# Graph convolution with layer norm, then capacity-limited top-1 mixture-of-experts feed-forward

A Trainium2 kernel in Tile, and a series of changes to it. Each change is traced through the code, then its result is given.

Edges are taken 128 at a time: gather fetches source rows by indirect DMA from the Pool queue, onehot builds a weighted one-hot matrix on VectorE, and product sums up to G = 15 of these products in PSUM. route scores chunks of up to eight 128-token tiles against eight experts, and put scatters each token's 514-float row into the DRAM tile buf, which has 16 pages of 128 rows per expert and two empty pages from row 16384 on. listing names pages that have filled; load reads them and the expert's weights on the SP queue, products and finish run the two-layer network, and send scatters the results to out. rest handles each expert's partly filled last page and up to LEFT = 24 full pages that remain. Dependencies tracked from the accesses to each tile order the queues, except where declare_no_dep removes an edge.

## The inputs

The reference program's inputs, by name, type and shape:

~~~text
x: float32 [12500, 256]
src: int32 [212500]
dst: int32 [212500]
edge_weight: float32 [212500]
L0_gnn_W: float32 [256, 256]
L0_gnn_b: float32 [256]
L0_ffn_gate_w: float32 [256, 8]
L0_ffn_gate_b: float32 [8]
L0_ffn_w1: float32 [8, 256, 1024]
L0_ffn_b1: float32 [8, 1024]
L0_ffn_w2: float32 [8, 1024, 256]
L0_ffn_b2: float32 [8, 256]
~~~

## The kernel

This version passes the check below. Parts that the changes do not touch are left out, as marked.

~~~python
from contextlib import ExitStack
import concourse.bass as bass
import concourse.tile as tile
from concourse import mybir
from concourse.bass import ds, ts
from concourse.masks import make_identity
from concourse._compat import with_exitstack
F32 = mybir.dt.float32
I32 = mybir.dt.int32
U8 = mybir.dt.uint8
AF = mybir.ActivationFunctionType
ALU = mybir.AluOpType
AX = mybir.AxisListType
PSUM = bass.MemoryType.PSUM
DRAM = bass.MemoryType.DRAM
P = 128
N = 12500
D = 256
E = 8
F = 1024
C = 1954
NE = 212500
J = 8
NG = (NE + P * J - 1) // (P * J)
CH = 8
EPS = 1e-5
FLT_MAX = 3.4028234663852886e38
SKIP = 1 << 20
FULL = N // P
TAIL = N - FULL * P
NT = FULL + 1
CHUNKS = [(t, CH, P) for t in range(0, 88, CH)] + [(88, 5, P), (93, 4, P), (FULL, 1, TAIL)]
LCH = [(t, min(CH, FULL - t), P) for t in range(0, FULL, CH)] + [(FULL, 1, TAIL)]
RW = 2 * D + 2
PE_ = (C + P - 1) // P
NP_ = E * PE_
FILL = float(1 << 20)
SLOTS = [(2, n) for n in (0, 3, 4, 4, 4, 4, 4, 4, 4, 2)] + [(1, n) for n in (10, 4, 3)]
assert len(SLOTS) == len(CHUNKS) - 1
LEFT = 24
LEAD = 16
AHEAD = 8
LOADED = 20
PACE = {1: 2.3, 2: 3.0}
RB = 5
RAW = RB * len(LCH)
KT = (NE + P - 1) // P
G = 15
GE = G * P
GROUPS = [(k, min(G, KT - k)) for k in range(0, KT, G)]
NGR = len(GROUPS)
PER = NE // N
MARGIN = 768
def groups_of(t):
    return range(max(0, (P * PER * t - MARGIN) // GE),
                 min(NGR - 1, (P * PER * (t + 1) + MARGIN - 1) // GE) + 1)
SLOPE = GE / PER
LOW = -(MARGIN - 1) / PER
HIGH = (GE + MARGIN) / PER
for _g in range(NGR):
    _t = [t for t in range(NT) if _g in groups_of(t)]
    assert P * _t[0] <= max(0, _g * SLOPE + LOW)
    assert P * (_t[-1] + 1) >= min(N, _g * SLOPE + HIGH)
@with_exitstack
def gnn_moe_kernel(ctx: ExitStack, tc: tile.TileContext, x, src, dst, ew, wT, gb, gate_w, gate_b,
                   w1, b1, w2, b2, out):
    nc = tc.nc
    consts = ctx.enter_context(tc.tile_pool(name="consts", bufs=1))
    dram = ctx.enter_context(tc.tile_pool(name="dram", bufs=1, space=DRAM))
    feat = dram.tile([N, D], F32, name="feat")
    buf = dram.tile([(NP_ + 2) * P, RW], F32, name="buf")
    ident = consts.tile([P, P], F32, name="ident")
    make_identity(nc, ident)
    ones = consts.tile([P, P], F32, name="ones")
    nc.vector.memset(ones, 1.0)
    cols = consts.tile([P, P], F32, name="cols")
    nc.gpsimd.iota(cols, pattern=[[1, P]], base=0, channel_multiplier=0,
                   allow_small_or_imprecise_dtypes=True)
    pcol = consts.tile([P, 1], F32, name="pcol")
    nc.gpsimd.iota(pcol, pattern=[[1, 1]], base=0, channel_multiplier=1,
                   allow_small_or_imprecise_dtypes=True)
    tokc = consts.tile([P, NT], F32, name="tokc")
    nc.gpsimd.iota(tokc, pattern=[[P, NT]], base=0, channel_multiplier=1,
                   allow_small_or_imprecise_dtypes=True)
    upto = consts.tile([P, P], F32, name="upto")
    nc.vector.tensor_scalar(upto, cols, pcol, None, op0=ALU.is_ge)
    before = consts.tile([P, P], F32, name="before")
    nc.vector.tensor_scalar(before, cols, pcol, None, op0=ALU.is_lt)
    mine = consts.tile([P, E], F32, name="mine")
    lo = consts.tile([P, E], F32, name="lo")
    nc.vector.tensor_scalar(mine, cols[:, :E], float(PE_), pcol, op0=ALU.mult, op1=ALU.is_le)
    nc.vector.tensor_scalar(lo, cols[:, :E], 1.0, float(PE_), op0=ALU.add, op1=ALU.mult)
    nc.vector.tensor_scalar(lo, lo, pcol, None, op0=ALU.is_gt)
    nc.vector.tensor_mul(mine, mine, lo)
    page_of = consts.tile([P, 2], F32, name="page_of")
    page0 = consts.tile([P, 1], F32, name="page0")
    tmp8 = consts.tile([P, E], F32, name="tmp8")
    nc.vector.tensor_mul(tmp8, mine, cols[:, :E])
    nc.vector.tensor_reduce(page_of[:, 1:2], tmp8, axis=AX.X, op=ALU.add)
    nc.vector.tensor_scalar(page_of[:, 0:1], pcol, float(P), -float(NP_ * P), op0=ALU.mult,
                            op1=ALU.add)
    nc.vector.tensor_scalar(page0, page_of[:, 1:2], -float(PE_), pcol, op0=ALU.mult, op1=ALU.add)
    nc.vector.tensor_scalar(page0, page0, float(P), None, op0=ALU.mult)
    even = consts.tile([P, 1], F32, name="even")
    nc.vector.tensor_reduce(even, ident.rearrange("p (q a) -> p a q", a=2)[:, 0, :], axis=AX.X,
                            op=ALU.add)
    pair_of = consts.tile([P, 2], F32, name="pair_of")
    nc.vector.tensor_scalar(pair_of, page_of, even, None, op0=ALU.mult)
    need = consts.tile([P, 1], F32, name="need")
    nc.vector.tensor_scalar(need, even, float(P), float(P), op0=ALU.mult, op1=ALU.add)
    n_bad = consts.tile([1, 1], I32, name="n_bad")
    gb_sb = consts.tile([P, D], F32, name="gb_sb")
    wT_sb = consts.tile([P, 2, D], F32, name="wT_sb")
    gw_sb = consts.tile([P, 2, E], F32, name="gw_sb")
    gateb_sb = consts.tile([P, E], F32, name="gateb_sb")
    keep = ctx.enter_context(tc.tile_pool(name="keep", bufs=1))
    run = keep.tile([P, E], F32, name="run")
    posted = keep.tile([P, 1], F32, name="posted")
    place_of = keep.tile([P, 1], F32, name="place_of")
    listed = keep.tile([P, 1], F32, name="listed")
    taken = keep.tile([P, 1], F32, name="taken")
    left_i = keep.tile([1, 1], I32, name="left_i")
    def load_rows(t, src_rows, t0, nt, rows, eng):
        eng.dma_start(t[:rows, :nt, :],
                      src_rows[t0 * P:t0 * P + nt * rows, :].rearrange("(j p) d -> p j d", p=rows))
    def store_rows(dst_rows, t, t0, nt, rows, eng):
        return eng.dma_start(
            dst_rows[t0 * P:t0 * P + nt * rows, :].rearrange("(j p) d -> p j d", p=rows),
            t[:rows, :nt, :])
    def ln_new(pool, n=CH):
        return pool.tile([P, n, 6], F32, name="bn"), pool.tile([P, n, 2], F32, name="mv")
    def ln_stats(ln, x_, j, rows):
        nc.vector.bn_stats(ln[0][:rows, j, :], x_)
        nc.vector.bn_aggr(ln[1][:rows, j, :], ln[0][:rows, j, :])
    def ln_root(pool, v, n, rows):
        s = pool.tile([P, n], F32, name="sd")
        nc.scalar.activation(s[:rows, :], v[:rows, :], AF.Sqrt)
        return s
    def ln_inverse(pool, v, s, n, rows):
        r = pool.tile([P, n], F32, name="rs")
        nc.vector.reciprocal(r[:rows, :], s[:rows, :])
        q = pool.tile([P, n], F32, name="rq")
        nc.vector.tensor_mul(q[:rows, :], r[:rows, :], r[:rows, :])
        nc.vector.tensor_mul(q[:rows, :], q[:rows, :], v[:rows, :])
        nc.vector.tensor_scalar(q[:rows, :], q[:rows, :], -0.5, 1.5, op0=ALU.mult, op1=ALU.add)
        nc.vector.tensor_mul(r[:rows, :], r[:rows, :], q[:rows, :])
        return r
    def ln_scale(pool, ln, nt, rows):
        v = pool.tile([P, nt], F32, name="ve")
        nc.vector.tensor_scalar_add(v[:rows, :], ln[1][:rows, :nt, 1], EPS)
        yield
        s = ln_root(pool, v, nt, rows)
        yield
        return ln_inverse(pool, v, s, nt, rows)
    def through(g):
        while True:
            try:
                next(g)
            except StopIteration as e:
                return e.value
    def ln_apply(xn, x_, ln, r, j, rows):
        nc.vector.tensor_scalar(xn, x_, ln[1][:rows, j, 0:1], r[:rows, j:j + 1], op0=ALU.subtract,
                                op1=ALU.mult)
    class Ffn:
        def __init__(self, p3, p4, ps_m, ps_t, ps_h, ps_y):
            self.p3, self.p4 = p3, p4
            self.ps_m, self.ps_t, self.ps_h, self.ps_y = ps_m, ps_t, ps_h, ps_y
            self.puts, self.sends, self.loads = [], [], []
            self.paired = False
            self.before = None
            nc.vector.memset(run, 0.0)
            nc.vector.memset(posted, 0.0)
            nc.vector.memset(place_of, -1.0)
            nc.vector.memset(listed, 0.0)
            nc.vector.memset(taken, 0.0)
        def fill(self):
            fill = self.p3.tile([P, RW], F32, name="fill", bufs=1)
            nc.vector.memset(fill, FILL)
            v = buf.rearrange("(a p) d -> p a d", p=P)
            for a in range(0, NP_ + 2, 10):
                n = min(10, NP_ + 2 - a)
                nc.sync.dma_start(v[:, a:a + n, :], fill[:, None, :].to_broadcast([P, n, RW]))
                yield
        def psum(self, name):
            return self.ps_m.tile([P, 512], F32, name="ms")
        def route(self, rt, ln, t0, nt, rows):
            p3 = self.p3
            xn = rt[:, :, 0:D]
            yield
            r = yield from ln_scale(p3, ln, nt, rows)
            o = store_rows(out, rt[:, :, D:2 * D], t0, nt, rows, nc.scalar)
            for i in self.sends:
                tc.declare_no_dep(o.ins, i.ins, reason="pages hold tokens of earlier chunks")
            lgs = p3.tile([P, CH, E], F32, name="lgs")
            for j in range(min(nt, 2)):
                ln_apply(xn[:rows, j, :], rt[:rows, j, D:2 * D], ln, r, j, rows)
                yield
            yield
            for j in range(nt):
                if j + 2 < nt:
                    ln_apply(xn[:rows, j + 2, :], rt[:rows, j + 2, D:2 * D], ln, r, j + 2, rows)
                pt = self.ps_t.tile([P, 512], F32, name="pT")
                for k in range(2):
                    nc.tensor.transpose(pt[:, k * P:k * P + rows], xn[:rows, j, k * P:(k + 1) * P],
                                        ident[:rows, :rows])
                xT = p3.tile([P, 2, P], F32, name="xT", bufs=3)
# ... lines 207 to 210 left out
                for k in range(2):
                    nc.tensor.matmul(pl[:rows, :], xT[:, k, :rows], gw_sb[:, k, :],
                                     start=(k == 0), stop=(k == 1))
                nc.vector.tensor_add(lgs[:rows, j, :], pl[:rows, :], gateb_sb[:rows, :])
            yield
            def small(name, last=E, dt=F32):
                t = p3.tile([P, CH, last], dt, name=name)
                return t[:rows, :nt, :]
            def along(t):
                return t.to_broadcast([rows, nt, E])
            def per_e(t):
                return t[:rows, None, :].to_broadcast([rows, nt, E])
            lg = lgs[:rows, :nt, :]
            mx = small("mx", 1)
            nc.vector.tensor_reduce(mx, lg, axis=AX.X, op=ALU.max)
            rank = small("rank")
            nc.vector.tensor_scalar(rank, per_e(cols[:, :E]), -1.0, float(E), op0=ALU.mult, op1=ALU.add)
            eq = small("eq")
            nc.vector.tensor_tensor(eq, lg, along(mx), op=ALU.is_equal)
            nc.vector.tensor_mul(eq, eq, rank)
            best = small("best", 1)
            nc.vector.tensor_reduce(best, eq, axis=AX.X, op=ALU.max)
            oh = small("oh")
            nc.vector.tensor_tensor(oh, rank, along(best), op=ALU.is_equal)
# ... lines 235 to 264 left out
            def put(j):
                s = nc.gpsimd.indirect_dma_start(
                    out=buf[:, :], out_offset=bass.IndirectOffsetOnAxis(ap=to[:, j, :], axis=0),
                    in_=rt[:rows, j, :], in_offset=None, bounds_check=NP_ * P - 1, oob_is_err=False)
                for i in self.puts:
                    if i is not self.before:
                        tc.declare_no_dep(s.ins, i.ins, reason="each token has a row of its own")
                for i in self.loads:
                    tc.declare_no_dep(s.ins, i.ins, reason="pages that are read are full")
                self.puts.append(s)
                self.before = s
            self.put = [(put, j) for j in range(nt)]
        def split(self):
            back = self.p3.tile([P, 1], F32, name="back")
            nc.vector.tensor_tensor(back, place_of, taken, op=ALU.is_ge)
            nc.vector.tensor_sub(posted, posted, back)
            nc.vector.tensor_copy(listed, taken)
        def listing(self, of, n, count=False):
            p3 = self.p3
            if of == 1 and self.paired:
                self.split()
            self.paired = of == 2
            c8 = p3.tile([P, E], F32, name="c8")
            nc.vector.tensor_mul(c8, run, mine)
            c = p3.tile([P, 1], F32, name="c1")
            nc.vector.tensor_reduce(c, c8, axis=AX.X, op=ALU.add)
            nc.vector.tensor_scalar(c, c, float(C), page0, op0=ALU.min, op1=ALU.subtract)
            new = p3.tile([P, 1], F32, name="new")
            nc.vector.tensor_scalar(new, c, need if of == 2 else float(P), None, op0=ALU.is_ge)
            nc.vector.tensor_tensor(new, new, posted, op=ALU.is_gt)
            nc.vector.tensor_add(posted, posted, new)
            one = new
            if of == 2:
                one = p3.tile([P, 1], F32, name="one")
                nc.vector.tensor_mul(one, new, even)
            yield
            yield
            pn = self.psum("pn")
            nc.tensor.matmul(pn[:, 0:1], upto, one, start=True, stop=True)
            nc.tensor.matmul(pn[:, 1:2], ones, one, start=True, stop=True)
            at = p3.tile([P, 1], F32, name="at")
            nc.vector.tensor_scalar(at, pn[:, 0:1], listed, place_of, op0=ALU.add, op1=ALU.subtract)
            nc.vector.tensor_scalar(at, at, -1.0, new, op0=ALU.add, op1=ALU.mult)
            nc.vector.tensor_add(place_of, place_of, at)
            nc.vector.tensor_add(listed, listed, pn[:, 1:2])
            oh = p3.tile([P, 32], F32, name="ohp")
            nc.vector.tensor_scalar(oh[:, :n], cols[:, :n], taken, place_of, op0=ALU.add,
                                    op1=ALU.is_equal)
            yield
            yield
            pi = self.psum("pi")
            for i in range(2):
                nc.tensor.matmul(pi[0:1, i * 32:i * 32 + n],
                                 (page_of if of == 1 else pair_of)[:, i:i + 1], oh[:, :n],
                                 start=True, stop=True)
            li = p3.tile([1, 2, 32], I32, name="li", bufs=3)
            nc.vector.tensor_scalar(li[:, 0, :n], pi[0:1, 0:n], float(NP_ * P), None, op0=ALU.add)
            nc.vector.tensor_copy(li[:, 1, :n], pi[0:1, 32:32 + n])
            if count:
                nc.vector.tensor_sub(left_i, listed[0:1, :], taken[0:1, :])
            nc.vector.tensor_scalar(taken, taken, float(n), listed, op0=ALU.add, op1=ALU.min)
            self.li = li
        def last(self):
            p3 = self.p3
            c8 = p3.tile([P, E], F32, name="c8")
            nc.vector.tensor_mul(c8, run, mine)
            c = p3.tile([P, 1], F32, name="c1")
            nc.vector.tensor_reduce(c, c8, axis=AX.X, op=ALU.add)
            nc.vector.tensor_scalar(c, c, float(C), page0, op0=ALU.min, op1=ALU.subtract)
            some = p3.tile([P, 1], F32, name="some")
            nc.vector.tensor_scalar(some, c, 1.0, None, op0=ALU.is_ge)
            nc.vector.scalar_tensor_tensor(some, c, float(P), some, op0=ALU.is_lt, op1=ALU.mult)
            nc.vector.tensor_scalar(c8, mine, some, None, op0=ALU.mult)
            pi = self.psum("pi")
            nc.tensor.matmul(pi[0:1, :E], page_of[:, 0:1], c8, start=True, stop=True)
            lp = p3.tile([1, E], I32, name="lp", bufs=1)
            nc.vector.tensor_scalar(lp, pi[0:1, :E], float(NP_ * P), None, op0=ALU.add)
            return lp
        def load(self, of, li, i, e=None):
            p4 = self.p4
            at = li[0:1, 0, i:i + 1] if e is None else li[0:1, e:e + 1]
            row = nc.values_load(at, engines=[mybir.EngineType.SP], min_val=0, max_val=NP_ * P,
                                 skip_runtime_bounds_check_because="a page, or the empty one")
            if e is None:
                e = nc.values_load(li[0:1, 1, i:i + 1], engines=[mybir.EngineType.SP], min_val=0,
                                   max_val=E - 1,
                                   skip_runtime_bounds_check_because="an expert")
            pg = p4.tile([P, 2, RW], F32, name="pg")
            self.loads.append(nc.sync.dma_start(
                pg[:, :of, :], buf[ds(row, of * P), :].rearrange("(a p) d -> p a d", p=P)))
            return (of, pg) + self.weights(e)
        def weights(self, e):
            p4 = self.p4
            b1_sb = p4.tile([P, F // P], F32, name="b1_sb", bufs=3)
            nc.sync.dma_start(b1_sb, b1[:, ds(e, 1), :].rearrange("p a f -> p (a f)"))
            b2_sb = p4.tile([P, D], F32, name="b2_sb", bufs=3)
            nc.sync.dma_start(b2_sb, b2[ds(e, 1), :].rearrange("a d -> (a d)").partition_broadcast(P))
            w1_sb = p4.tile([P, 2, F], F32, name="w1_sb", bufs=3)
            nc.sync.dma_start(w1_sb, w1[ds(e, 1)].rearrange("a (k p) f -> p (a k) f", p=P))
            w2_sb = p4.tile([P, F // P, D], F32, name="w2_sb", bufs=3)
            nc.sync.dma_start(w2_sb, w2[ds(e, 1)].rearrange("a (f p) d -> p (a f) d", p=P))
            return w1_sb, w2_sb, b1_sb, b2_sb
        def turn(self, of, pg):
            n = of * P
            pt = self.ps_t.tile([P, 512], F32, name="pT")
            for k in range(2):
                for a in range(of):
                    nc.tensor.transpose(pt[:, k * n + a * P:k * n + (a + 1) * P],
                                        pg[:, a, k * P:(k + 1) * P], ident)
            xT = self.p4.tile([P, 4 * P], F32, name="gT")
            nc.scalar.copy(xT[:, :2 * n], pt[:, :2 * n])
            return xT
        def products(self, of, pg, w1_sb, w2_sb, b1_sb, b2_sb, xT, between=None):
            p4, n = self.p4, of * P
            hT = p4.tile([P, F // P, 2 * P], F32, name="hT", bufs=1)
            per = 512 // n
            for f0 in range(0, F // P, per):
                ph = self.ps_h.tile([P, 512], F32, name="ph")
                for f in range(f0, f0 + per):
                    c = (f - f0) * n
                    for k in range(2):
                        nc.tensor.matmul(ph[:, c:c + n], w1_sb[:, k, f * P:(f + 1) * P],
                                         xT[:, k * n:(k + 1) * n], start=(k == 0), stop=(k == 1))
                for f in range(f0, f0 + per):
                    c = (f - f0) * n
                    nc.scalar.activation(hT[:, f, :n], ph[:, c:c + n], AF.Relu, bias=b1_sb[:, f:f + 1])
                yield 1
            if between:
                between()
            py = self.ps_y.tile([P, 2, D], F32, name="py")
            for a in range(of):
                for f in range(F // P):
                    nc.tensor.matmul(py[:, a, :], hT[:, f, a * P:(a + 1) * P], w2_sb[:, f, :],
                                     start=(f == 0), stop=(f == F // P - 1))
                    if f == 3 or f == 7 and a < of - 1:
                        yield 1
            self.out = self.finish(of, pg, py, b2_sb)
        def finish(self, of, pg, py, b2_sb):
            p4 = self.p4
            y = p4.tile([P, 2, D], F32, name="y", bufs=1)
            yv = y[:, :of, :]
            nc.vector.tensor_add(yv, py[:, :of, :], b2_sb[:, None, :].to_broadcast([P, of, D]))
            yield 1
            for a in range(of):
                nc.scalar.activation(y[:, a, :], y[:, a, :], AF.Copy, scale=pg[:, a, 2 * D:2 * D + 1])
            yield 1
            fin = p4.tile([P, 2, D], U8, name="fin")
            nc.vector.tensor_scalar(fin[:, :of, :], yv, 0.0, 0.0, op0=ALU.mult, op1=ALU.is_equal)
            hi = p4.tile([P, 2, D], F32, name="hi", bufs=1)
            nc.vector.tensor_scalar(hi[:, :of, :], yv, FLT_MAX, 1e4, op0=ALU.is_gt, op1=ALU.mult)
            z = p4.tile([P, 2, D], F32, name="z")
            zv = z[:, :of, :]
            nc.vector.tensor_scalar(zv, yv, -FLT_MAX, -1e4, op0=ALU.is_lt, op1=ALU.mult)
            yield 1
            nc.vector.tensor_add(zv, zv, hi[:, :of, :])
            nc.vector.copy_predicated(zv, fin[:, :of, :], yv)
            nc.vector.tensor_add(zv, zv, pg[:, :of, D:2 * D])
            to = p4.tile([P, 2, 1], I32, name="tok")
            nc.vector.tensor_copy(to[:, :of, :], pg[:, :of, 2 * D + 1:RW])
            def send(a):
                s = nc.gpsimd.indirect_dma_start(
                    out=out[:, :], out_offset=bass.IndirectOffsetOnAxis(ap=to[:, a, :], axis=0),
                    in_=z[:, a, :], in_offset=None, bounds_check=N - 1, oob_is_err=False)
                for o in self.sends:
                    if o is not self.before:
                        tc.declare_no_dep(s.ins, o.ins, reason="each token is in one page")
                self.sends.append(s)
                self.before = s
# ... lines 433 to 436 left out
                yield 1
        def page(self, of, li, i):
            got = self.load(of, li, i)
            through(self.products(*got, self.turn(*got[:2])))
            through(self.out)
        def rest(self):
            lp = self.last()
            got, turned = {}, {}
            for e in range(2):
                got[e] = self.load(1, lp, 0, e)
            through(self.listing(1, LEFT, count=True))
            turned[0] = self.turn(*got[0][:2])
            for e in range(E):
                if e + 2 < E:
                    got[e + 2] = self.load(1, lp, 0, e + 2)
                def between():
                    if e + 1 < E:
                        turned[e + 1] = self.turn(*got[e + 1][:2])
                through(self.products(*got[e], turned[e], between))
                through(self.out)
            left = nc.values_load(left_i, min_val=0, max_val=LEFT,
                                  skip_runtime_bounds_check_because="a count of pages")
            with tc.If(left > 0):
                self.sends, self.before = [], None
                for i in range(4):
                    self.page(1, self.li, i)
                with tc.If(left > 4):
                    self.sends = []
                    for i in range(4, LEFT):
                        self.page(1, self.li, i)
    with tc.tile_pool(name="edges", bufs=1) as edges:
        src_i = edges.tile([P, NG * J], I32, name="src_i")
        w_sb = edges.tile([P, NG * J], F32, name="w_sb")
        rel = edges.tile([P, NG * J], F32, name="rel")
        win = edges.tile([P, NGR], F32, name="win")
        with tc.tile_pool(name="p2", bufs=32) as p2, tc.tile_pool(name="p2h", bufs=12) as p2h, \
                tc.tile_pool(name="p2o", bufs=2) as p2o, tc.tile_pool(name="p3", bufs=2) as p3, \
                tc.tile_pool(name="p4", bufs=2) as p4, tc.tile_pool(
                    name="ps_e", bufs=2, space=PSUM) as ps_e, tc.tile_pool(
                        name="ps_m", bufs=2, space=PSUM) as ps_m, tc.tile_pool(
                            name="ps_t", bufs=1, space=PSUM) as ps_t, tc.tile_pool(
                                name="ps_h", bufs=2, space=PSUM) as ps_h, tc.tile_pool(
                                    name="ps_y", bufs=1, space=PSUM) as ps_y, tc.manual_schedule():
            ffn = Ffn(p3, p4, ps_m, ps_t, ps_h, ps_y)
            sums, ms, hs = {}, {}, {}
            pool_q, pages = [], []
            def gather(k):
                m = p2.tile([P, D], F32, name="m")
                nc.gpsimd.indirect_dma_start(
                    out=m, out_offset=None, in_=x[:, :] if k < RAW else feat[:, :],
                    in_offset=bass.IndirectOffsetOnAxis(ap=src_i[:, k:k + 1], axis=0))
                ffn.before = None
                ms[k] = m
            def onehot(k):
                h = p2h.tile([P, P], F32, name="h")
                nc.vector.tensor_scalar(h, cols, rel[:, k:k + 1], w_sb[:, k:k + 1], op0=ALU.is_equal,
                                        op1=ALU.mult)
                hs[k] = h
            def product(k):
                j = k % G
                if j == 0:
                    product.pw = ps_e.tile([P, D], F32, name="pw")
                last = j == GROUPS[k // G][1] - 1
                nc.tensor.matmul(product.pw, hs.pop(k), ms.pop(k), start=(j == 0), stop=last)
                if last:
                    ws = p2o.tile([P, D], F32, name="ws", bufs=6)
                    nc.scalar.copy(ws, product.pw)
                    sums[k // G] = ws
            def nodes():
                xs, shifts = [], {}
                def shift(t):
                    for g in groups_of(t) if t < NT else ():
                        s = p2o.tile([P, P], F32, name="s", bufs=8)
                        nc.vector.tensor_scalar(s, cols, float(P * t), win[:, g:g + 1], op0=ALU.add,
                                                op1=ALU.is_equal)
                        shifts[t, g] = s
                for c, (t0, nt, rows) in enumerate(CHUNKS):
                    rt = p3.tile([P, CH, RW], F32, name="rt")
                    ln = ln_new(p3)
                    for t in range(t0, t0 + nt):
                        for i in range(len(xs), min(t + 3, NT)):
                            x_ = p3.tile([P, D], F32, name="xt", bufs=4)
# ... lines 519 to 528 left out
                        aT = p2o.tile([P, 2 * P], F32, name="aT")
# ... lines 530 to 571 left out
            dst_i = p3.tile([P, NG * J], I32, name="dst_i", tag="rt")
            dst_f = p3.tile([P, NG * J], F32, name="dst_f", tag="rt")
            base = p3.tile([P, NGR], F32, name="base", bufs=1)
            def minus(t, of):
                a = KT // G * G
                nc.vector.tensor_sub(t[:, :a].rearrange("p (g j) -> p g j", j=G),
                                     dst_f[:, :a].rearrange("p (g j) -> p g j", j=G),
                                     of[:, :KT // G, None].to_broadcast([P, KT // G, G]))
                if a < KT:
                    nc.vector.tensor_sub(t[:, a:KT], dst_f[:, a:KT],
                                         of[:, KT // G:KT // G + 1].to_broadcast([P, KT - a]))
            def places():
                nc.vector.tensor_copy(dst_f, dst_i)
                pb = ffn.psum("pb")[:, :NGR]
                nc.tensor.matmul(pb, ones[0:1, :], dst_f[0:1, 0:KT:G], start=True, stop=True)
                nc.scalar.copy(base, pb)
                minus(rel, base)
                nc.vector.tensor_scalar(win, base, pcol, None, op0=ALU.add)
            def check():
                line = p3.tile([P, NGR], F32, name="line", bufs=1)
                nc.vector.tensor_scalar(line, cols[:, :NGR], SLOPE, None, op0=ALU.mult)
                off = p4.tile([P, NG * J], F32, name="off", tag="w1_sb", bufs=3)
                minus(off, line)
                yield
                good = p4.tile([P, NG * J], F32, name="good", tag="w2_sb", bufs=3)
# ... lines 597 to 603 left out
                cnt = p3.tile([P, 1], F32, name="cnt", bufs=1)
# ... lines 605 to 609 left out
            B = CH + RB
            def table():
# ... lines 612 to 614 left out
                for i in range(n + 3):
                    if i < n:
                        t0, nt, rows = LCH[i]
                        xts[i] = p4.tile([P, CH, D], F32, name="xt", tag="w1_sb", bufs=3)
# ... lines 619 to 626 left out
                    if 0 <= i - 1 < n:
                        batch[i - 1] = p3.tile([P, 2, RB], F32, name="sums", bufs=3)
                        for j in range(RB):
                            junk = p3.tile([P, D], F32, name="junk", bufs=1)
                            nc.scalar.activation(junk, ms[(i - 1) * RB + j], AF.Identity,
                                                 accum_out=batch[i - 1][:, 0, j:j + 1])
                    if 0 <= i - 2 < n:
                        sq[i - 2] = p3.tile([P, RB], F32, name="squares")
                        for j in range(RB):
                            junk = p3.tile([P, D], F32, name="junk", bufs=1)
# ... lines 637 to 639 left out
                    if i >= 1:
                        r = ln_inverse(p3, vs[i - 1], ss[i - 1], B, P)
                        nb = p3.tile([P, B], F32, name="nb")
                        nc.vector.scalar_tensor_tensor(nb, lns[i - 1][1][:, :, 0], -1.0, r,
                                                       op0=ALU.mult, op1=ALU.mult)
                    if 0 <= i - 1 < n:
                        t0, nt, rows = LCH[i - 1]
                        xt = xts.pop(i - 1)
                        xn = p4.tile([P, CH, D], F32, name="xn", tag="w2_sb", bufs=3)
# ... lines 649 to 671 left out
                    if 0 <= i - 1 < n:
                        nc.vector.tensor_scalar(batch[i - 1][:, 1, :], batch[i - 1][:, 0, :], -1.0 / D,
                                                None, op0=ALU.mult)
                    if 0 <= i - 2 < n:
                        nc.vector.tensor_scalar(mv[:, CH:, 0], batch[i - 2][:, 1, :], -1.0, None,
                                                op0=ALU.mult)
                        nc.vector.tensor_scalar(mv[:, CH:, 1], sq[i - 2], 1.0 / D, None, op0=ALU.mult)
                    else:
                        nc.vector.memset(mv[:, CH:, :], 1.0)
                    vs[i] = p3.tile([P, B], F32, name="ve")
                    nc.vector.tensor_scalar_add(vs[i], mv[:, :, 1], EPS)
                    ss[i] = ln_root(p3, vs[i], B, P)
                    if i >= 4:
                        for k in range((i - 4) * RB, (i - 3) * RB):
                            onehot(k)
                            product(k)
                nc.sync.dma_start(wT_sb, wT.rearrange("(k p) o -> p k o", p=P))
                nc.sync.dma_start(gb_sb, gb.partition_broadcast(P))
                nc.sync.dma_start(gw_sb, gate_w.rearrange("(k p) e -> p k e", p=P))
                nc.sync.dma_start(gateb_sb, gate_b.partition_broadcast(P))
                return (n - 1) * RB
            done = table()
            made = done
            now, outs = [RAW], []
            a, b = nodes(), None
            extra = [ffn.fill(), check()]
            alive = True
            while alive or pages or b or outs:
                s = now[0]
                if s < KT:
# ... lines 702 to 705 left out
                else:
                    for o in outs[:1]:
                        if next(o, None) is None:
                            outs.remove(o)
                while made < min(KT, max(done, s - LEAD) + AHEAD):
                    onehot(made)
                    made += 1
# ... lines 713 to 717 left out
                if alive:
                    alive = next(a, 0) is None
                if pages and not b:
                    b = experts(now)
                if b and next(b, 0) == 0:
# ... lines 723 to 729 left out
    with tc.If(some > 0):
        acc = dram.tile([N + P, D], F32, name="acc")
        with tc.tile_pool(name="p2z", bufs=1) as pz:
            zeros = pz.tile([P, D], F32, name="zeros")
            nc.vector.memset(zeros, 0.0)
            nc.sync.dma_start(acc[:NT * P, :].rearrange("(j p) d -> p j d", p=P),
                              zeros[:, None, :].to_broadcast([P, NT, D]))
            nc.sync.dma_start(acc[N:, :], zeros)
        with tc.tile_pool(name="p2s", bufs=2) as q, tc.tile_pool(
                name="ps2s", bufs=2, space=PSUM) as qs:
            spare = q.tile([P, 1], F32, name="spare", bufs=1)
            nc.vector.tensor_scalar_add(spare, pcol, float(N))
            with tc.For_i(0, NG, 1) as g:
                s8 = q.tile([P, J], I32, name="s8")
                nc.sync.dma_start(s8, src[:, ds(g, 1), :].rearrange("p a j -> p (a j)"))
                d8i = q.tile([P, J], I32, name="d8i")
                nc.sync.dma_start(d8i, dst[:, ds(g, 1), :].rearrange("p a j -> p (a j)"))
                w8 = q.tile([P, J], F32, name="w8")
                nc.sync.dma_start(w8, ew[:, ds(g, 1), :].rearrange("p a j -> p (a j)"))
                d8 = q.tile([P, J], F32, name="d8")
                nc.vector.tensor_copy(d8, d8i)
                for j in range(J):
                    m = q.tile([P, D], F32, name="sm", bufs=3)
# ... lines 753 to 755 left out
                    mw = q.tile([P, D], F32, name="smw")
                    nc.vector.tensor_scalar_mul(mw, m, w8[:, j:j + 1])
                    d = d8[:, j:j + 1]
                    pd = qs.tile([P, P], F32, name="pd")
                    nc.tensor.transpose(pd, d.to_broadcast([P, P]), ident)
                    same = q.tile([P, P], F32, name="same")
                    nc.vector.tensor_scalar(same, pd, d, None, op0=ALU.is_equal)
                    pm = qs.tile([P, D], F32, name="pm")
                    nc.tensor.matmul(pm, same, mw, start=True, stop=True)
                    sm = q.tile([P, D], F32, name="ssum")
                    nc.scalar.copy(sm, pm)
                    scr = q.tile([P, P], F32, name="scr")
                    dup = q.tile([P, 1], F32, name="dup")
# ... lines 769 to 771 left out
                    away = q.tile([P, 1], F32, name="away")
                    nc.vector.tensor_sub(away, spare, d)
                    nc.vector.tensor_mul(away, away, dup)
                    idx = q.tile([P, 1], I32, name="sidx")
# ... lines 776 to 779 left out
        with tc.tile_pool(name="q3", bufs=2) as p3, tc.tile_pool(name="q4", bufs=2) as p4, \
                tc.tile_pool(name="qs_m", bufs=2, space=PSUM) as ps_m, tc.tile_pool(
                    name="qs_t", bufs=1, space=PSUM) as ps_t, tc.tile_pool(
                        name="qs_h", bufs=2, space=PSUM) as ps_h, tc.tile_pool(
# ... lines 784 to 786 left out
            for c, (t0, nt, rows) in enumerate(CHUNKS):
                rt = p3.tile([P, CH, RW], F32, name="rt")
                xt = p3.tile([P, CH, D], F32, name="xt")
                load_rows(xt, x, t0, nt, rows, nc.sync)
                at = p3.tile([P, CH, D], F32, name="at8")
                load_rows(at, acc, t0, nt, rows, nc.sync)
                ln = ln_new(p3)
                for j in range(nt):
                    pt = ps_t.tile([P, 512], F32, name="pT")
# ... lines 796 to 798 left out
                    aT = p3.tile([P, 2, P], F32, name="qT")
# ... lines 800 to 817 left out
def kernel(x, src, dst, edge_weight, L0_gnn_W, L0_gnn_b, L0_ffn_gate_w, L0_ffn_gate_b,
# ... lines 819 to 822 left out
    def by_group(a, mode):
        a = np.pad(np.asarray(a), (0, NG * J * P - NE), mode=mode)
        return np.ascontiguousarray(a.reshape(NG, J, P).transpose(2, 0, 1))
# ... lines 826 to 841 left out
    for name, a in ins.items():
        a = np.ascontiguousarray(a)
        arrays[f"in_{name}"] = a
        args.append(nc.dram_tensor(f"in_{name}", a.shape, mybir.dt.from_np(a.dtype),
                                   kind="ExternalInput").ap())
    args.append(nc.dram_tensor("out_0", (N, D), F32, kind="ExternalOutput").ap())
# ... lines 848 to 852 left out
~~~

## The check

Each version is built for the chip and then run in the instruction-level simulator with its race detector on. The run must end, and the outputs must be finite and agree with the reference within bounds. A version can fail by a data race (a PSUM bank conflict among them), a semaphore race, a deadlock, NaN or inf, wrong values, a read of memory that it has not written, or a refusal by the build. The simulator fills memory that was never written with NaN and refuses most reads of bytes that still belong to an earlier tile. Tile gives a tile its slot at its first write; tiles of one tag take their slots in the order in which the code first writes them, while other ready work may be reordered; a deadlock over slots is found when the kernel is built.

## Change 1, to the kernel above

~~~diff
--- before.py
+++ after.py
@@ -174,13 +174,11 @@
             nc.vector.memset(listed, 0.0)
             nc.vector.memset(taken, 0.0)
         def fill(self):
-            fill = self.p3.tile([P, RW], F32, name="fill", bufs=1)
+            fill = self.fill_rows = self.p3.tile([P, RW], F32, name="fill", bufs=1)
             nc.vector.memset(fill, FILL)
             v = buf.rearrange("(a p) d -> p a d", p=P)
-            for a in range(0, NP_ + 2, 10):
-                n = min(10, NP_ + 2 - a)
-                nc.sync.dma_start(v[:, a:a + n, :], fill[:, None, :].to_broadcast([P, n, RW]))
-                yield
+            nc.sync.dma_start(v[:, NP_:, :], fill[:, None, :].to_broadcast([P, 2, RW]))
+            yield
         def psum(self, name):
             return self.ps_m.tile([P, 512], F32, name="ms")
         def route(self, rt, ln, t0, nt, rows):
~~~

The change keeps the tile of FILL values as fill_rows and writes it only to the two pages of buf after the first NP_, where every page was written before. Two things are to be checked: whether every row of a partly filled page that load reads for rest has been written, and whether each row number that listing gives names only full pages or those two.

rest calls `self.load(1, lp, 0, e)` for experts 0 and 1 and the same with e + 2 for the others, and load copies all 128 rows of `buf[ds(row, of * P), :]`. last picks the page whose token count c satisfies 1 <= c < 128. put scatters one row per token, so such a page receives c rows from it; the other 128 - c came from fill's loop over all pages. `v[:, NP_:, :]` now covers rows 16384 to 16639 alone. Such a page must exist: 12500 = 97 * 128 + 84, so some expert's count is no multiple of 128, and a count cut to C = 1954 leaves 34 tokens in a sixteenth page. Rows of that page are read without having been written.

In listing, a column of oh without a match sums to 0 and gives row 16384, which is filled. A single page needs c >= 128 and an even page of a pair c >= 256, so listing's numbers are safe.

The page load in rest therefore reads NaN from buf. On a chip, stale bytes would also replace FILL as the token index that send checks against N - 1.

Verdict: it produces NaN or inf.

Result: the version produced NaN or inf.

~~~text
NonfiniteError: buf_61 has 10794 nan elements, 16.40625%
~~~

## Change 2, to the kernel above

~~~diff
--- before.py
+++ after.py
@@ -69,6 +69,7 @@
     dram = ctx.enter_context(tc.tile_pool(name="dram", bufs=1, space=DRAM))
     feat = dram.tile([N, D], F32, name="feat")
     buf = dram.tile([(NP_ + 2) * P, RW], F32, name="buf")
+    b1_of = dram.tile([E, P, F // P], F32, name="b1_of")
     ident = consts.tile([P, P], F32, name="ident")
     make_identity(nc, ident)
     ones = consts.tile([P, P], F32, name="ones")
@@ -174,13 +175,11 @@
             nc.vector.memset(listed, 0.0)
             nc.vector.memset(taken, 0.0)
         def fill(self):
-            fill = self.p3.tile([P, RW], F32, name="fill", bufs=1)
+            fill = self.fill_rows = self.p3.tile([P, RW], F32, name="fill", bufs=1)
             nc.vector.memset(fill, FILL)
             v = buf.rearrange("(a p) d -> p a d", p=P)
-            for a in range(0, NP_ + 2, 10):
-                n = min(10, NP_ + 2 - a)
-                nc.sync.dma_start(v[:, a:a + n, :], fill[:, None, :].to_broadcast([P, n, RW]))
-                yield
+            nc.sync.dma_start(v[:, NP_:, :], fill[:, None, :].to_broadcast([P, 2, RW]))
+            yield
         def psum(self, name):
             return self.ps_m.tile([P, 512], F32, name="ms")
         def route(self, rt, ln, t0, nt, rows):
@@ -335,11 +334,30 @@
             nc.vector.tensor_scalar(some, c, 1.0, None, op0=ALU.is_ge)
             nc.vector.scalar_tensor_tensor(some, c, float(P), some, op0=ALU.is_lt, op1=ALU.mult)
             nc.vector.tensor_scalar(c8, mine, some, None, op0=ALU.mult)
+            both = p3.tile([P, 2, E], F32, name="both")
+            nc.vector.tensor_scalar(both[:, 0, :], c8, page_of[:, 0:1], None, op0=ALU.mult)
+            nc.vector.tensor_scalar(both[:, 1, :], c8, c, None, op0=ALU.mult)
             pi = self.psum("pi")
-            nc.tensor.matmul(pi[0:1, :E], page_of[:, 0:1], c8, start=True, stop=True)
+            nc.tensor.matmul(pi[:, :2 * E], ones, both.rearrange("p a e -> p (a e)"), start=True,
+                             stop=True)
             lp = p3.tile([1, E], I32, name="lp", bufs=1)
             nc.vector.tensor_scalar(lp, pi[0:1, :E], float(NP_ * P), None, op0=ALU.add)
-            return lp
+            nc.vector.tensor_scalar(both[:, 0, :], pi[:, :E], pcol, float(NP_ * P), op0=ALU.add,
+                                    op1=ALU.add)
+            nc.vector.tensor_scalar(both[:, 1, :], pi[:, E:2 * E], pcol, float(SKIP), op0=ALU.is_gt,
+                                    op1=ALU.mult)
+            behind = p3.tile([P, E], I32, name="behind", bufs=1)
+            nc.vector.tensor_add(behind, both[:, 0, :], both[:, 1, :])
+            return lp, behind
+        def load_last(self, lp, behind, e):
+            s = nc.gpsimd.indirect_dma_start(
+                out=buf[:, :], out_offset=bass.IndirectOffsetOnAxis(ap=behind[:, e:e + 1], axis=0),
+                in_=self.fill_rows, in_offset=None, bounds_check=NP_ * P - 1, oob_is_err=False)
+            for i in self.closed:
+                tc.declare_no_dep(s.ins, i.ins, reason="each expert has pages of its own")
+            got = self.load(1, lp, 0, e)
+            self.closed += [s, self.loads[-1]]
+            return got
         def load(self, of, li, i, e=None):
             p4 = self.p4
             at = li[0:1, 0, i:i + 1] if e is None else li[0:1, e:e + 1]
@@ -356,13 +374,13 @@
         def weights(self, e):
             p4 = self.p4
             b1_sb = p4.tile([P, F // P], F32, name="b1_sb", bufs=3)
-            nc.sync.dma_start(b1_sb, b1[:, ds(e, 1), :].rearrange("p a f -> p (a f)"))
+            nc.sync.dma_start(b1_sb, b1_of[ds(e, 1)].rearrange("a p f -> p (a f)"))
             b2_sb = p4.tile([P, D], F32, name="b2_sb", bufs=3)
             nc.sync.dma_start(b2_sb, b2[ds(e, 1), :].rearrange("a d -> (a d)").partition_broadcast(P))
             w1_sb = p4.tile([P, 2, F], F32, name="w1_sb", bufs=3)
             nc.sync.dma_start(w1_sb, w1[ds(e, 1)].rearrange("a (k p) f -> p (a k) f", p=P))
             w2_sb = p4.tile([P, F // P, D], F32, name="w2_sb", bufs=3)
-            nc.sync.dma_start(w2_sb, w2[ds(e, 1)].rearrange("a (f p) d -> p (a f) d", p=P))
+            nc.sync.dma_start(w2_sb, w2[ds(e, 1)].rearrange("a (p f) d -> p (a f) d", p=P))
             return w1_sb, w2_sb, b1_sb, b2_sb
         def turn(self, of, pg):
             n = of * P
@@ -383,7 +401,7 @@
                 for f in range(f0, f0 + per):
                     c = (f - f0) * n
                     for k in range(2):
-                        nc.tensor.matmul(ph[:, c:c + n], w1_sb[:, k, f * P:(f + 1) * P],
+                        nc.tensor.matmul(ph[:, c:c + n], w1_sb[:, k, f:F:F // P],
                                          xT[:, k * n:(k + 1) * n], start=(k == 0), stop=(k == 1))
                 for f in range(f0, f0 + per):
                     c = (f - f0) * n
@@ -440,15 +458,15 @@
             through(self.products(*got, self.turn(*got[:2])))
             through(self.out)
         def rest(self):
-            lp = self.last()
-            got, turned = {}, {}
+            lp, behind = self.last()
+            got, turned, self.closed = {}, {}, []
             for e in range(2):
-                got[e] = self.load(1, lp, 0, e)
+                got[e] = self.load_last(lp, behind, e)
             through(self.listing(1, LEFT, count=True))
             turned[0] = self.turn(*got[0][:2])
             for e in range(E):
                 if e + 2 < E:
-                    got[e + 2] = self.load(1, lp, 0, e + 2)
+                    got[e + 2] = self.load_last(lp, behind, e + 2)
                 def between():
                     if e + 1 < E:
                         turned[e + 1] = self.turn(*got[e + 1][:2])
~~~

The change fills only the empty pages of buf, has load_last scatter fill rows behind each expert's tokens, takes biases from b1_of, and renumbers hidden units in w1_sb and w2_sb. Two things are to be checked: whether behind names exactly the rows of each last page that hold no token, and whether every element of b1_of is written before weights reads it.

The product with ones gives every partition, for expert e, the last page's first row less 16384 and its token count c. `both[:, 0, :]` becomes row + p, and `both[:, 1, :]` is SKIP = 1048576 where c > p and 0 elsewhere. For p < c the sum exceeds the bounds_check of 16383 and is dropped; for p >= c it names row + p. An expert without such a page gets 16384 + p, dropped too. behind names exactly the free rows.

The name b1_of enters with this diff, so no unchanged line can use it. The diff uses it twice: `b1_of = dram.tile([E, P, F // P], F32, name="b1_of")` reserves the memory, and `nc.sync.dma_start(b1_sb, b1_of[ds(e, 1)].rearrange("a p f -> p (a f)"))` reads it. load returns `(of, pg) + self.weights(e)`, so the first page loaded already copies 128 * 8 = 1024 elements that nothing wrote.

Those elements are NaN, and they are meant for `bias=b1_sb[:, f:f + 1]` of every hidden unit. On a chip the biases would be whatever HBM held.

Verdict: it produces NaN or inf.

Result: the version produced NaN or inf.

~~~text
NonfiniteError: b1_of_62 has 1024 nan elements, 100%
~~~

## Change 3, to the kernel above

~~~diff
--- before.py
+++ after.py
@@ -69,6 +69,7 @@
     dram = ctx.enter_context(tc.tile_pool(name="dram", bufs=1, space=DRAM))
     feat = dram.tile([N, D], F32, name="feat")
     buf = dram.tile([(NP_ + 2) * P, RW], F32, name="buf")
+    b1_of = dram.tile([E, P, F // P], F32, name="b1_of")
     ident = consts.tile([P, P], F32, name="ident")
     make_identity(nc, ident)
     ones = consts.tile([P, P], F32, name="ones")
@@ -174,13 +175,11 @@
             nc.vector.memset(listed, 0.0)
             nc.vector.memset(taken, 0.0)
         def fill(self):
-            fill = self.p3.tile([P, RW], F32, name="fill", bufs=1)
+            fill = self.fill_rows = self.p3.tile([P, RW], F32, name="fill", bufs=1)
             nc.vector.memset(fill, FILL)
             v = buf.rearrange("(a p) d -> p a d", p=P)
-            for a in range(0, NP_ + 2, 10):
-                n = min(10, NP_ + 2 - a)
-                nc.sync.dma_start(v[:, a:a + n, :], fill[:, None, :].to_broadcast([P, n, RW]))
-                yield
+            nc.sync.dma_start(v[:, NP_:, :], fill[:, None, :].to_broadcast([P, 2, RW]))
+            yield
         def psum(self, name):
             return self.ps_m.tile([P, 512], F32, name="ms")
         def route(self, rt, ln, t0, nt, rows):
@@ -335,11 +334,32 @@
             nc.vector.tensor_scalar(some, c, 1.0, None, op0=ALU.is_ge)
             nc.vector.scalar_tensor_tensor(some, c, float(P), some, op0=ALU.is_lt, op1=ALU.mult)
             nc.vector.tensor_scalar(c8, mine, some, None, op0=ALU.mult)
+            both = p3.tile([P, 2, E], F32, name="both")
+            nc.vector.tensor_scalar(both[:, 0, :], c8, page_of[:, 0:1], None, op0=ALU.mult)
+            nc.vector.tensor_scalar(both[:, 1, :], c8, c, None, op0=ALU.mult)
             pi = self.psum("pi")
-            nc.tensor.matmul(pi[0:1, :E], page_of[:, 0:1], c8, start=True, stop=True)
+            nc.tensor.matmul(pi[:, :2 * E], ones, both.rearrange("p a e -> p (a e)"), start=True,
+                             stop=True)
             lp = p3.tile([1, E], I32, name="lp", bufs=1)
             nc.vector.tensor_scalar(lp, pi[0:1, :E], float(NP_ * P), None, op0=ALU.add)
-            return lp
+            nc.vector.tensor_scalar(both[:, 0, :], pi[:, :E], pcol, float(NP_ * P), op0=ALU.add,
+                                    op1=ALU.add)
+            nc.vector.tensor_scalar(both[:, 1, :], pi[:, E:2 * E], pcol, float(SKIP), op0=ALU.is_gt,
+                                    op1=ALU.mult)
+            behind = p3.tile([P, E], I32, name="behind", bufs=1)
+            nc.vector.tensor_add(behind, both[:, 0, :], both[:, 1, :])
+            return lp, behind
+        def load_last(self, lp, behind, e):
+            s = nc.gpsimd.indirect_dma_start(
+                out=buf[:, :], out_offset=bass.IndirectOffsetOnAxis(ap=behind[:, e:e + 1], axis=0),
+                in_=self.fill_rows, in_offset=None, bounds_check=NP_ * P - 1, oob_is_err=False)
+            for i in self.closed:
+                tc.declare_no_dep(s.ins, i.ins, reason="each expert has pages of its own")
+            got = self.load(1, lp, 0, e)
+            for i in self.closed:
+                tc.declare_no_dep(self.loads[-1].ins, i.ins, reason="each expert has pages of its own")
+            self.closed += [s, self.loads[-1]]
+            return got
         def load(self, of, li, i, e=None):
             p4 = self.p4
             at = li[0:1, 0, i:i + 1] if e is None else li[0:1, e:e + 1]
@@ -356,7 +376,7 @@
         def weights(self, e):
             p4 = self.p4
             b1_sb = p4.tile([P, F // P], F32, name="b1_sb", bufs=3)
-            nc.sync.dma_start(b1_sb, b1[:, ds(e, 1), :].rearrange("p a f -> p (a f)"))
+            nc.sync.dma_start(b1_sb, b1_of[ds(e, 1)].rearrange("a p f -> p (a f)"))
             b2_sb = p4.tile([P, D], F32, name="b2_sb", bufs=3)
             nc.sync.dma_start(b2_sb, b2[ds(e, 1), :].rearrange("a d -> (a d)").partition_broadcast(P))
             w1_sb = p4.tile([P, 2, F], F32, name="w1_sb", bufs=3)
@@ -383,7 +403,7 @@
                 for f in range(f0, f0 + per):
                     c = (f - f0) * n
                     for k in range(2):
-                        nc.tensor.matmul(ph[:, c:c + n], w1_sb[:, k, f * P:(f + 1) * P],
+                        nc.tensor.matmul(ph[:, c:c + n], w1_sb[:, k, f:F:F // P],
                                          xT[:, k * n:(k + 1) * n], start=(k == 0), stop=(k == 1))
                 for f in range(f0, f0 + per):
                     c = (f - f0) * n
@@ -440,15 +460,15 @@
             through(self.products(*got, self.turn(*got[:2])))
             through(self.out)
         def rest(self):
-            lp = self.last()
-            got, turned = {}, {}
+            lp, behind = self.last()
+            got, turned, self.closed = {}, {}, []
             for e in range(2):
-                got[e] = self.load(1, lp, 0, e)
+                got[e] = self.load_last(lp, behind, e)
             through(self.listing(1, LEFT, count=True))
             turned[0] = self.turn(*got[0][:2])
             for e in range(E):
                 if e + 2 < E:
-                    got[e + 2] = self.load(1, lp, 0, e + 2)
+                    got[e + 2] = self.load_last(lp, behind, e + 2)
                 def between():
                     if e + 1 < E:
                         turned[e + 1] = self.turn(*got[e + 1][:2])
@@ -687,6 +707,9 @@
                             product(k)
                 nc.sync.dma_start(wT_sb, wT.rearrange("(k p) o -> p k o", p=P))
                 nc.sync.dma_start(gb_sb, gb.partition_broadcast(P))
+                for e in range(E):
+                    nc.sync.dma_start(b1_of[e].rearrange("p f -> (p f)").rearrange(
+                        "(a q) -> a q", q=P), b1[:, e, :].rearrange("q a -> a q"))
                 nc.sync.dma_start(gw_sb, gate_w.rearrange("(k p) e -> p k e", p=P))
                 nc.sync.dma_start(gateb_sb, gate_b.partition_broadcast(P))
                 return (n - 1) * RB
~~~

The change scatters fill rows behind each expert's last tokens, drops load_last's dependencies on entries of closed, fills b1_of from b1, and takes w1_sb's columns with a stride. Two things are to be checked: whether w1_sb, b1_sb and w2_sb give each hidden unit the same partition and f, and whether each load still waits for all writes of the rows it reads.

products now takes `w1_sb[:, k, f:F:F // P]` with F // P = 8, that is columns f, f + 8, ..., f + 1016, so partition p of `hT[:, f, :n]` holds hidden unit 8p + f. b1[q, e, a] is the bias of unit 128a + q; the copy puts it at flat position 128a + q of b1_of[e], and reading eight per partition gives b1_sb[p, f] unit 8p + f, in agreement. w2_sb still comes from `"a (f p) d -> p (a f) d"`, which puts row 128f + p at partition p. Equality of 8p + f and 128f + p needs 7p = 127f, true only for (0, 0) and (127, 7). The other 1022 of 1024 units meet another unit's row of w2.

At the second place, closed holds only earlier experts' entries when the loop runs, because `self.closed += [s, self.loads[-1]]` follows it. A load keeps its edges on its own scatter and on the puts, so pg is right.

py nevertheless sums activations against the wrong rows of w2, and send scatters these wrong expert results into out.

Verdict: it gives wrong values.

Result: the version gave wrong values.

~~~text
output 0 (12500, 256): relative error 1.160e-01 (under 2e-2 is asked for); farthest at (2403, 62): -0.5143068432807922 for 0.9369813203811646
~~~

## Change 4, to the kernel above

~~~diff
--- before.py
+++ after.py
@@ -69,6 +69,7 @@
     dram = ctx.enter_context(tc.tile_pool(name="dram", bufs=1, space=DRAM))
     feat = dram.tile([N, D], F32, name="feat")
     buf = dram.tile([(NP_ + 2) * P, RW], F32, name="buf")
+    b1_of = dram.tile([E, P, F // P], F32, name="b1_of")
     ident = consts.tile([P, P], F32, name="ident")
     make_identity(nc, ident)
     ones = consts.tile([P, P], F32, name="ones")
@@ -174,13 +175,11 @@
             nc.vector.memset(listed, 0.0)
             nc.vector.memset(taken, 0.0)
         def fill(self):
-            fill = self.p3.tile([P, RW], F32, name="fill", bufs=1)
+            fill = self.fill_rows = self.p3.tile([P, RW], F32, name="fill", bufs=1)
             nc.vector.memset(fill, FILL)
             v = buf.rearrange("(a p) d -> p a d", p=P)
-            for a in range(0, NP_ + 2, 10):
-                n = min(10, NP_ + 2 - a)
-                nc.sync.dma_start(v[:, a:a + n, :], fill[:, None, :].to_broadcast([P, n, RW]))
-                yield
+            nc.sync.dma_start(v[:, NP_:, :], fill[:, None, :].to_broadcast([P, 2, RW]))
+            yield
         def psum(self, name):
             return self.ps_m.tile([P, 512], F32, name="ms")
         def route(self, rt, ln, t0, nt, rows):
@@ -335,11 +334,30 @@
             nc.vector.tensor_scalar(some, c, 1.0, None, op0=ALU.is_ge)
             nc.vector.scalar_tensor_tensor(some, c, float(P), some, op0=ALU.is_lt, op1=ALU.mult)
             nc.vector.tensor_scalar(c8, mine, some, None, op0=ALU.mult)
+            both = p3.tile([P, 2, E], F32, name="both")
+            nc.vector.tensor_scalar(both[:, 0, :], c8, page_of[:, 0:1], None, op0=ALU.mult)
+            nc.vector.tensor_scalar(both[:, 1, :], c8, c, None, op0=ALU.mult)
             pi = self.psum("pi")
-            nc.tensor.matmul(pi[0:1, :E], page_of[:, 0:1], c8, start=True, stop=True)
+            nc.tensor.matmul(pi[:, :2 * E], ones, both.rearrange("p a e -> p (a e)"), start=True,
+                             stop=True)
             lp = p3.tile([1, E], I32, name="lp", bufs=1)
             nc.vector.tensor_scalar(lp, pi[0:1, :E], float(NP_ * P), None, op0=ALU.add)
-            return lp
+            nc.vector.tensor_scalar(both[:, 0, :], pi[:, :E], pcol, float(NP_ * P), op0=ALU.add,
+                                    op1=ALU.add)
+            nc.vector.tensor_scalar(both[:, 1, :], pi[:, E:2 * E], pcol, float(SKIP), op0=ALU.is_gt,
+                                    op1=ALU.mult)
+            behind = p3.tile([P, E], I32, name="behind", bufs=1)
+            nc.vector.tensor_add(behind, both[:, 0, :], both[:, 1, :])
+            return lp, behind
+        def load_last(self, lp, behind, e):
+            s = nc.gpsimd.indirect_dma_start(
+                out=buf[:, :], out_offset=bass.IndirectOffsetOnAxis(ap=behind[:, e:e + 1], axis=0),
+                in_=self.fill_rows, in_offset=None, bounds_check=NP_ * P - 1, oob_is_err=False)
+            for i in self.closed:
+                tc.declare_no_dep(s.ins, i.ins, reason="each expert has pages of its own")
+            got = self.load(1, lp, 0, e)
+            self.closed += [s, self.loads[-1]]
+            return got
         def load(self, of, li, i, e=None):
             p4 = self.p4
             at = li[0:1, 0, i:i + 1] if e is None else li[0:1, e:e + 1]
@@ -356,13 +374,13 @@
         def weights(self, e):
             p4 = self.p4
             b1_sb = p4.tile([P, F // P], F32, name="b1_sb", bufs=3)
-            nc.sync.dma_start(b1_sb, b1[:, ds(e, 1), :].rearrange("p a f -> p (a f)"))
+            nc.sync.dma_start(b1_sb, b1_of[ds(e, 1)].rearrange("a p f -> p (a f)"))
             b2_sb = p4.tile([P, D], F32, name="b2_sb", bufs=3)
             nc.sync.dma_start(b2_sb, b2[ds(e, 1), :].rearrange("a d -> (a d)").partition_broadcast(P))
             w1_sb = p4.tile([P, 2, F], F32, name="w1_sb", bufs=3)
             nc.sync.dma_start(w1_sb, w1[ds(e, 1)].rearrange("a (k p) f -> p (a k) f", p=P))
             w2_sb = p4.tile([P, F // P, D], F32, name="w2_sb", bufs=3)
-            nc.sync.dma_start(w2_sb, w2[ds(e, 1)].rearrange("a (f p) d -> p (a f) d", p=P))
+            nc.sync.dma_start(w2_sb, w2[ds(e, 1)].rearrange("a (p f) d -> p (a f) d", p=P))
             return w1_sb, w2_sb, b1_sb, b2_sb
         def turn(self, of, pg):
             n = of * P
@@ -383,7 +401,7 @@
                 for f in range(f0, f0 + per):
                     c = (f - f0) * n
                     for k in range(2):
-                        nc.tensor.matmul(ph[:, c:c + n], w1_sb[:, k, f * P:(f + 1) * P],
+                        nc.tensor.matmul(ph[:, c:c + n], w1_sb[:, k, f:F:F // P],
                                          xT[:, k * n:(k + 1) * n], start=(k == 0), stop=(k == 1))
                 for f in range(f0, f0 + per):
                     c = (f - f0) * n
@@ -440,15 +458,15 @@
             through(self.products(*got, self.turn(*got[:2])))
             through(self.out)
         def rest(self):
-            lp = self.last()
-            got, turned = {}, {}
+            lp, behind = self.last()
+            got, turned, self.closed = {}, {}, []
             for e in range(2):
-                got[e] = self.load(1, lp, 0, e)
+                got[e] = self.load_last(lp, behind, e)
             through(self.listing(1, LEFT, count=True))
             turned[0] = self.turn(*got[0][:2])
             for e in range(E):
                 if e + 2 < E:
-                    got[e + 2] = self.load(1, lp, 0, e + 2)
+                    got[e + 2] = self.load_last(lp, behind, e + 2)
                 def between():
                     if e + 1 < E:
                         turned[e + 1] = self.turn(*got[e + 1][:2])
@@ -687,6 +705,9 @@
                             product(k)
                 nc.sync.dma_start(wT_sb, wT.rearrange("(k p) o -> p k o", p=P))
                 nc.sync.dma_start(gb_sb, gb.partition_broadcast(P))
+                for e in range(E):
+                    nc.sync.dma_start(b1_of[e].rearrange("p f -> (p f)").rearrange(
+                        "(a q) -> a q", q=P), b1[:, e, :].rearrange("q a -> a q"))
                 nc.sync.dma_start(gw_sb, gate_w.rearrange("(k p) e -> p k e", p=P))
                 nc.sync.dma_start(gateb_sb, gate_b.partition_broadcast(P))
                 return (n - 1) * RB
~~~

The change fills only buf's empty pages up front, scatters fill rows behind each expert's last tokens, and renumbers hidden units through b1_of, w1_sb and w2_sb. Two things are to be checked: whether b1_of, w1_sb and w2_sb give each hidden unit the same partition and f, and whether behind names exactly the rows of each last page that hold no token.

With F // P = 8, `w1_sb[:, k, f:F:F // P]` takes columns f, f + 8, ..., f + 1016, so partition p at f is hidden unit 8p + f. `"a (p f) d -> p (a f) d"` puts row 8p + f of w2 at partition p, index f. b1[q, e, a] is the bias of unit 128a + q; each of eight copies in table writes it to flat position 128a + q of b1_of[e], all 1024 elements, and weights reads eight per partition, so b1_sb[p, f] is unit 8p + f. All three agree, and the sum over units is only reordered.

After the product with ones, every partition holds the last page's row less 16384 and its count c. behind is row + p, plus SKIP = 1048576 where c > p. Indices for p < c exceed the bounds_check of 16383 and are dropped; p from c to 127 names the free rows. With no such page, 16384 + p is dropped, and the load reads an empty page that fill wrote.

s is traced before its load and both touch buf, so the load waits for it. The edges that load_last removes from s lead to other experts' scatters and loads, whose rows do not overlap those that s writes. table is called before the loop that starts experts, so weights reads b1_of after its copies. Every row read has been written.

Verdict: it passes the check.

Result: the version passed the check.

## Change 5, on top of change 4

~~~diff
--- before.py
+++ after.py
@@ -356,6 +356,8 @@
             for i in self.closed:
                 tc.declare_no_dep(s.ins, i.ins, reason="each expert has pages of its own")
             got = self.load(1, lp, 0, e)
+            for i in self.closed:
+                tc.declare_no_dep(self.loads[-1].ins, i.ins, reason="each expert has pages of its own")
             self.closed += [s, self.loads[-1]]
             return got
         def load(self, of, li, i, e=None):
~~~

The change declares, in load_last, that each expert's page load has no dependency on the scatters and loads already in closed. Two things are to be checked: whether no scatter in closed writes a row that a later expert's load reads, and whether each load still waits for its own scatter and for the puts that wrote its page.

page_of gives expert e pages 16e to 16e + 15, rows 2048e to 2048e + 2047. The indices that its scatter keeps are row + p, with p from c to 127, inside one of those pages. The others carry SKIP = 1048576 or, for an expert without a partly filled page, start at 16384, and the bounds_check of 16383 drops them. Another expert's load reads 128 rows of its own page, or rows 16384 to 16511, which `v[:, NP_:, :]` wrote. The rows are disjoint, and two loads only read, so the removed edges guarded nothing.

While the new loop runs, closed holds only earlier experts' scatters and loads: `self.closed += [s, self.loads[-1]]` comes after it. `self.loads[-1]` is the page copy, since weights appends nothing, and its edge on its own s stays. The puts sit in self.puts and never enter closed, so the edges on them stay as well.

The Trainium skill's page "DMA: Bandwidth & Descriptors" says that a full completion count, not queue order, shows that data has landed; each load still waits so for every writer of its rows.

Verdict: it passes the check.

Result: the version passed the check.
